# A change to a kernel

A Trainium2 kernel in raw Bass. Each change is traced through the code before it is run; then its result is given, and at the end why.

## The inputs

From the reference program:

~~~python
kernel_name = 'mk_xattn_seq_d4_seqx_r4_e2b37e'
~~~

The reference program's inputs, by name, type and shape:

~~~text
x: float32 [2, 1024, 256]
ctx_1024: float32 [2, 77, 256]
itok_BxS_0_255: int32 [2, 1024]
mask_Bx1x1xS2_if1: int32 [2, 1, 1, 77]
L0_xattn_w_qkv: float32 [256, 768]
L0_xattn_b_qkv: float32 [768]
L0_xattn_w_ckv: float32 [256, 512]
L0_xattn_b_ckv: float32 [512]
L0_xattn_g1: float32 [256]
L0_xattn_be1: float32 [256]
L0_xattn_g2: float32 [256]
L0_xattn_be2: float32 [256]
L0_xattn_gf: float32 [256]
L0_xattn_bf: float32 [256]
L0_xattn_w1: float32 [256, 1024]
L0_xattn_b1: float32 [1024]
L0_xattn_w2: float32 [1024, 256]
L0_xattn_b2: float32 [256]
L1_xattn_Wq: float32 [3, 256, 256]
L1_xattn_bq: float32 [3, 256]
L1_xattn_Wk: float32 [3, 256, 256]
L1_xattn_bk: float32 [3, 256]
L1_xattn_Wv: float32 [3, 256, 256]
L1_xattn_bv: float32 [3, 256]
L1_xattn_gamma: float32 [3, 256]
L1_xattn_beta: float32 [3, 256]
L1_xattn_Wff: float32 [3, 256, 256]
L1_xattn_bff: float32 [3, 256]
L2_xattn_gamma_q: float32 [256]
L2_xattn_gamma_kv: float32 [256]
L2_xattn_Wq: float32 [256, 256]
L2_xattn_Wk: float32 [256, 256]
L2_xattn_Wv: float32 [256, 256]
L2_xattn_Wo: float32 [256, 256]
L3_xattn_wv: float32 [16, 16]
L3_xattn_wk: float32 [16, 16]
L3_xattn_wq: float32 [16, 16]
L3_xattn_w_out: float32 [256, 256]
L3_xattn_b_out: float32 [256]
L3_xattn_g1: float32 [256]
L3_xattn_beta1: float32 [256]
L3_xattn_w_ff1: float32 [256, 1024]
L3_xattn_b_ff1: float32 [1024]
L3_xattn_w_ff2: float32 [1024, 256]
L3_xattn_b_ff2: float32 [256]
L3_xattn_g2: float32 [256]
L3_xattn_beta2: float32 [256]
~~~

## The kernel

This version passes the check below. Parts that the changes do not touch are left out, as marked.

~~~python
from contextlib import ExitStack
import concourse.bass as bass
from concourse import mybir
F32 = mybir.dt.float32
F32R = mybir.dt.float32r
BF16 = mybir.dt.bfloat16
I32 = mybir.dt.int32
ALU = mybir.AluOpType
ACT = mybir.ActivationFunctionType
AX = mybir.AxisListType
ds = bass.ds
B, T, D, F, SC = 2, 1024, 256, 1024, 77
P = 128
TOK = B * T
NT = TOK // P
TB = T // P
CH = 512
NC = TOK // CH
KT = D // P
# ... lines 20 to 22 left out
COLS = {"L0q": 0, "L0k": 2, "L0c": 4, "L0f": 6, "L1q": 14, "L1k": 20, "L3f": 26, "g1": 34, "be1": 36,
        "gf": 38, "bf": 40, "gamma": 42, "beta": 48, "gq": 54, "L3g1": 56, "L3beta1": 58}
NCOLS = 60
# ... lines 26 to 32 left out
M_ROWS = 3
SEMAPHORES = 45
class LoadSems:
    def __init__(self, s):
        (self.x, self.w0, self.w1a, self.w1b, self.w1c, self.w2, self.w3, self.ctx, self.masks, self.cleared,
         self.out) = s[0:11]
        self.x_chunks = s[11:15]
class NormSems:
    def __init__(self, s):
        self.step, self.var_ready, self.std_ready, self.scale_ready, self.normed, self.weighted, self.finished = s
class TurnSems:
    def __init__(self, s):
        self.turned, self.taken = s
class SquareSems:
    def __init__(self, s):
        self.product2, self.taken2 = s
class FeedForwardSems:
    def __init__(self, s):
        self.hid_product, self.hid_ready, self.hid_high, self.hid_split, self.hid_used, self.added, \
            self.x_high, self.x_split = s
class SplitSems:
    def __init__(self, s):
        self.w_high, self.w_low = s
class ProjectSems:
    def __init__(self, s):
        self.product, self.left, self.second_part, self.v_product, self.first_part = s
class StoreSems:
    def __init__(self, s):
        self.parts, self.values, self.split, self.v_taken = s[0:6], s[6:11], s[11], s[12]
class AttentionSems:
    def __init__(self, s):
        (self.s_ready, self.p_ready, self.gated, self.pv_tile, self.copied, self.chunk_ready, self.chunk_free,
         self.max_ready, self.max_split, self.cleared, self.summed, self.denominated, self.tile_summed,
         self.denominators_copied, self.first_rows) = s[0:15]
        self.loaded = s[15:22]
        self.rows_sent = s[22:25]
        self.triangle, self.second_summed = s[25:27]
class WindowSems:
    def __init__(self, s):
        (self.ctx_moments, self.ctx_rooted, self.ctx_scaled, self.ctx_turned, self.ctx_taken, self.kv_product,
         self.kv_copied, self.kv_split, self.moments, self.rooted, self.scaled, self.turned, self.taken, self.q_product,
         self.q_taken, self.k_gathered, self.k_used, self.v_gathered, self.v_taken, self.weighed, self.summed,
         self.o_turned, self.o_taken, self.o_product, self.added, self.ctx_weighted) = s
class QuerySems:
    def __init__(self, s):
        (self.x_turned, self.x_taken, self.product, self.rounded, self.taken, self.split, self.v_product, self.v_taken,
         self.v_stored) = s
class HotSems:
    def __init__(self, s):
# ... lines 82 to 88 stand in the diff
         self.v_ready, self.encoded, self.keyed, self.diagonal, self.scored, self.centred, self.raised, self.summed,
         self.weighed, self.p_turned, self.p_taken, self.valued, self.added) = s[0:20]
        self.stored, self.v_stored = s[20:24], s[24:28]
class FeatureItem:
    def __init__(self, mms, n, func, bias, reverse, dst):
        self.mms, self.n, self.func, self.bias, self.reverse, self.dst = mms, n, func, bias, reverse, dst
class ValueItem:
    def __init__(self, mms, p, row, g, dst):
        self.mms, self.p, self.row, self.g, self.dst = mms, p, row, g, dst
class KeyTile:
    def __init__(self, c, kind, j, diag, q0, first, last, index):
        self.c, self.kind, self.j, self.diag, self.q0 = c, kind, j, diag, q0
        self.first, self.last, self.index = first, last, index
class Attention:
    def __init__(self, dh, n, ctx, self_keys, causal, window, scale, masked, query_mask):
        self.dh, self.n, self.ctx, self.self, self.causal = dh, n, ctx, self_keys, causal
        self.window, self.scale, self.masked, self.query_mask = window, scale, masked, query_mask
class LayerItems:
    def __init__(self, features, values):
        self.features, self.values = features, values
class Weights:
    def __init__(self, qkv=None, ckv=None, w1=None, w2=None, out=None, bd=None):
        self.qkv, self.ckv, self.w1, self.w2, self.out, self.bd = qkv, ckv, w1, w2, out, bd
# ... lines 112 to 114 left out
def program(nc, ctx, a, out):
    def sb(name, shape, dt=F32):
        return ctx.enter_context(nc.sbuf_tensor(name, shape, dt))
    def lasting(prefix, n):
        return [ctx.enter_context(nc.semaphore(f"{prefix}_{i}")) for i in range(n)]
    sets = [[ctx.enter_context(nc.semaphore(f"set{r}_{i}")) for i in range(SEMAPHORES)] for r in range(3)]
    taken = {}
    def sems(stage, kind, count):
        n = taken.get(stage, 0)
        taken[stage] = n + count
        assert taken[stage] <= SEMAPHORES
        return kind(sets[stage % 3][n:n + count])
# ... lines 127 to 129 left out
    Y = sb("y_tok", [P, NT * D])
    XT = sb("x_feat", [P, NT * D])
    WA = sb("w_even", [P, 6656])
    WB = sb("w_odd", [P, 4096])
    RA = sb("rows_even", [P, len(ROWS_L3) + 1, D])
    RB = sb("rows_odd", [P, len(ROWS_L1), D])
    STK = sb("stacks", [P, 2, 8192], F32R)
    VS = sb("v_group", [P, 2, 1152])
    OT = sb("o_feat", [P, CH])
    OD = sb("o_denom", [64, CH])
    SCR = sb("scratch", [P, CH])
    MB = sb("mask_rows", [P, TOK], BF16)
    COL = sb("cols", [P, NCOLS])
    CTXN = sb("ctx_tok", [P, B, D])
    CTXT = sb("ctx_feat", [P, KT, B * SC])
# ... lines 145 to 150 left out
    ONES = sb("ones", [P, 32])
# ... lines 152 to 157 left out
    NB = sb("minus_mean_rstd", [P, NT])
# ... lines 159 to 166 left out
    KB = sb("key_bias", [P, NT])
# ... lines 168 to 173 left out
    PS = ctx.enter_context(nc.psum_tensor("banks", [P, 8, CH], F32))
    X2 = X[:, :, :].rearrange("p t d -> p (t d)")
    Y3 = Y[:, :].rearrange("p (t d) -> p t d", d=D)
    XTF = XT[:, :].rearrange("p (k n) -> p k n", k=KT)
# ... lines 178 to 202 left out
    W1 = [{n: wview(WB, (l % 2 * 4 + j) * 512, KT, D) for j, n in enumerate("qkvf")} for l in range(3)]
# ... lines 204 to 208 left out
    ld = LoadSems(lasting("load", 15))
# ... lines 210 to 273 left out
    def ln_steps(e, s, src, mode, eps, add=None, weighted=None, arrived=None):
# ... lines 275 to 312 left out
    def ln_vector(e, s, src, mode, eps, add=None, weighted=None, arrived=None):
# ... lines 314 to 328 left out
    def square_root(e, s, c):
        v = slice(4 * c, 4 * c + 4)
        e.wait_ge(s.var_ready, c + 1)
        e.activation(SD[:, v], VE[:, v], ACT.Sqrt).then_inc(s.std_ready, 1)
# ... lines 333 to 338 left out
    def ln_scalar(e, s, src, dst, mode, tn=None, cols=None):
# ... lines 340 to 355 left out
    def take_turned(e, s, c, cols=None):
# ... lines 357 to 366 left out
    def turn_scalar(e, s, cols=None):
        for c in range(NC):
            take_turned(e, s, c, cols)
    def turn_square_tensor(e, tn, sq, w, src, ready=None):
# ... lines 371 to 415 left out
        nf = nv = 0
# ... lines 417 to 439 left out
        last = None
# ... lines 441 to 466 left out
        last = None
# ... lines 468 to 517 left out
    def q_items(b, w, off, dst, bias, func, diag=False):
        its = []
        for half in range(T // CH):
# ... lines 521 to 530 left out
    def c_items(w, off, dst, bias, func, diag=False):
# ... lines 532 to 567 left out
        A = Attention(dh=dh, n=groups, ctx=ctx_keys, self_keys=self_keys, causal=causal, window=window, scale=scale,
                            masked=masked, query_mask=query_mask)
        A.sums = dh == 64 and self_keys
        A.s = sems(stage, AttentionSems, 27)
        A.nh = 4 if dh == 16 else 2
        A.slots = (3 if self_keys else 7) if dh == 16 else (2 if self_keys else 3)
        A.turn = 3
        A.loop = False
        A.ahead = 1 if self_keys else 2
        A.pairs = A.nh // 2
        A.tiles = []
# ... lines 579 to 588 left out
        A.triangles = 0
# ... lines 590 to 592 left out
        A.nt = len(A.tiles)
        A.nt0 = sum(t.c == 0 for t in A.tiles)
        A.steps = A.nt * A.pairs
        A.chunks = []
# ... lines 597 to 604 left out
        A.halved = self_keys and dh == 64
        A.norm, A.twice = norm, twice
        A.halves = [[i for i, (kind, h, of, _) in enumerate(A.chunks)
                     if (kind == "ctx" or of[0][0] < TB // 2) == (c == 0)] for c in range(2)]
        A.outs = ("E",) if dh == 16 else ("D", "E")
        A.parts = 3 if dh == 16 else 2
        A.work = [order(A, r) for r in range(-1, A.n + 1)]
        q_loads, kv_loads = (3, 4 * (ctx_keys + self_keys)) if dh == 16 else (3, 4)
        A.loads = q_loads + kv_loads * self_keys
        if dh == 64 and self_keys:
            A.loads = 4
        A.first_loads = (4 if dh == 16 else 7) * (not self_keys) + 4 * (dh == 64 and self_keys)
        A.constants_kept = constants_kept
        A.first_in_front = dh == 64
        return A
    def order(A, r):
# ... lines 621 to 642 left out
        if r == 0 and A.halved:
            start = A.nt0 - 2
            rest = products(0, A.halves[1])
# ... lines 646 to 651 stand in the diff
                    o[idx].append(x)
        elif r + A.ahead < A.n:
            for x in products(A.ahead):
                o[start + x[2] * (span - start) // len(A.chunks)].append(x)
        o[min(A.nt0 + 1, A.nt)].insert(0, ("C", 0, 0))
        if A.sums:
            o[A.nt0 + 2].append(("B", 0, 0))
        o[min(A.nt0 + 2 + late, A.nt)] += [(w, 0, 0) for w in A.outs]
# ... lines 660 to 665 stand in the diff
        width = [CH - t.q0 for t in A.tiles]
        taken_by = {0: COPIES, 1: OUTPUTS, A.nt0 + 1: COPIES, A.nt0 + 2: OUTPUTS, span: ROWS}
        def room(idx):
            cols = (width[idx] if idx < A.nt else 0) + (width[idx - 1] if idx > 0 else 0)
# ... lines 670 to 672 left out
        total, at, found = sum(room(idx) for _, idx in places), 0, []
        for when, idx in places:
            first, at = at, at + room(idx)
# ... lines 676 to 685 left out
        for items in A.work[r + 1]:
# ... lines 687 to 708 left out
    STK1 = STK[:, :, :].rearrange("p u n -> p (u n)")
# ... lines 710 to 734 left out
    def load_group(e, A, g, u, pieces=(0, 1, 2, 3), cols=slice(0, T)):
# ... lines 736 to 798 left out
        for part in range(A.parts):
# ... lines 800 to 810 left out
        for part in range(A.parts):
# ... lines 812 to 875 left out
    def attention_gpsimd(e, A):
        s = A.s
        for r in range(A.n if A.sums else 0):
            for t in A.tiles:
                e.wait_ge(s.p_ready, r * A.steps + t.index + 1)
# ... lines 881 to 891 left out
    def second_head_vector(e, A, t):
        r = A.n - 1
        e.wait_ge(A.s.p_ready, r * A.steps + t.index + 1)
# ... lines 895 to 901 left out
    def triangle_gpsimd(e, A):
        for g in range(A.n):
            for t in A.tiles:
                for pair in range(A.pairs if t.diag else 0):
                    e.wait_ge(A.s.p_ready, g * A.steps + t.index * A.pairs + pair + 1)
# ... lines 907 to 912 stand in the diff
        if w in "AL":
# ... lines 914 to 916 left out
            kind, h, qt, half = A.chunks[k]
            q, keys = slot16(A, v) if A.dh == 16 else slot64(A, v)[0::2]
            rows = K16 if A.dh == 16 else P
            if kind == "ctx":
                wide = SC if A.dh == 16 else SC + 1
                for j in range(qt):
# ... lines 923 to 927 left out
                    if add_mask:
                        b = (r + dg) // (A.n // B)
                        m = e.matmul(o, IDB[:, :], MB[:, b * SC:(b + 1) * SC], start=False, stop=True,
                                     skip_group_check=True)
            else:
                at = 0
                for qt, half in qt:
                    wide = min(CH, (qt + 1) * P - half * CH) if A.causal else CH
                    k0 = half * CH + (P if A.dh == 16 else 0)
# ... lines 937 to 942 stand in the diff
        else:
            e.wait_ge(s.copied if w == "E" else s.denominators_copied, (i * A.turn + (r + dg)) * 2 + (k + 1))
            rows = OT[:, :] if w == "E" else OD[:, :]
# ... lines 946 to 949 left out
    def attention_tensor(e, A):
# ... lines 951 to 975 left out
        def with_v(t, i, r):
            if t.diag:
                e.wait_ge(s.triangle, ((i * A.turn + r) * A.triangles + t.triangle) * A.pairs)
            else:
                e.wait_ge(s.p_ready, (i * A.turn + r) * A.steps + (t.index + 1) * A.pairs)
# ... lines 981 to 1050 left out
    def norm_vector(e, nm, l, r, idx):
# ... lines 1052 to 1059 left out
        if r == 1 and idx in (1, 4):
            c = idx // 4
            e.wait_ge(nm.normed, c + 1)
            e.tensor_tensor(four(X, c), four(Y3, c), wide(row(RB, ROWS_L1, f"gamma{l}")), ALU.mult).then_inc(nm.weighted, 1)
            e.drain()
            add_bias(c)
    def twice_scalar(e, n2, idx):
        if idx == 5:
            for c in range(NC // B):
                square_root(e, n2, c)
# ... lines 1070 to 1075 stand in the diff
        if idx == 5:
            for c in range(NC // B):
                scaling(e, n2, c)
        if idx in (9, 11):
            c = idx // 2 - 4
            e.wait_ge(n2.normed, 2 * c + 2)
            e.tensor_tensor(four(Y3, c), four(Y3, c), wide(row(RA, ROWS_L0, "g2")), ALU.mult).then_inc(n2.weighted, 2)
            second_moments(e, n2, c)
            variance(e, nf, c)
    def attention_scalar(e, A):
        s = A.s
        def run(i, r):
# ... lines 1088 to 1090 left out
            for t in A.tiles:
                for pair in range(A.pairs):
# ... lines 1093 to 1102 left out
                    else:
                        bias = 0.0
                        if A.masked:
                            b = g // (A.n // B)
                            col = b if t.kind == "ctx" else b * TB + t.j
                            bias = KB[:, col:col + 1]
                        e.activation(dst, PS[:, 2 * (st % 2):2 * (st % 2) + 2, 0:CH - t.q0], ACT.Exp, scale=A.scale,
                                     bias=bias).then_inc(s.p_ready, 1)
                if A.norm is not None and r == A.n // B:
# ... lines 1112 to 1117 stand in the diff
        maxp = MXP[:, 0:A.nh * TB * 3].rearrange("p (h t s) -> p h t s", h=A.nh, t=TB)
        maxf = MXP[:, 0:A.nh * TB * 3].rearrange("p (h s) -> p h s", s=3)
        kind, h, qt, half = A.chunks[i]
# ... lines 1121 to 1123 left out
        if kind == "ctx":
# ... lines 1125 to 1131 left out
            e.tensor_reduce(maxf[:, h:h + qt, 2], src, AX.X, ALU.max).then_inc(s.chunk_free, 1)
        elif A.masked:
            qt, half = qt[0]
            k0 = g // (A.n // B) * T + half * CH
            e.tensor_tensor_reduce(scratch, PS[:, bank, :], MB[:, k0:k0 + CH], 1.0, LOWEST, ALU.add, ALU.max,
                                   maxp[:, h, qt, half:half + 1]).then_inc(s.chunk_free, 1)
        else:
# ... lines 1139 to 1148 left out
            m.then_inc(s.chunk_free, 1)
# ... lines 1150 to 1170 left out
    def attention_vector(e, A):
# ... lines 1172 to 1198 left out
        def output(w, n, bank, g, c):
            if w == "D":
                den = PS[:, bank, 0:256].rearrange("p (j h w) -> p j h w", j=4, h=2)[:, :, :, 0]
                reciprocal(den, g, c).then_inc(s.chunk_free, 1)
# ... lines 1203 to 1212 left out
            e.tensor_tensor(dst, o[:, :, :, 0:A.dh], rc, ALU.mult).then_inc(s.chunk_free, 1)
        def run(i, r):
# ... lines 1215 to 1222 left out
            for idx, items in enumerate(numbered(A, i, r)):
# ... lines 1224 to 1226 left out
                for w, dg, k, n, bank in items:
                    if w == "C":
# ... lines 1229 to 1234 stand in the diff
                        e.tensor_copy(OD[:, :], PS[0:64, 5, :]).then_inc(s.denominators_copied, 1)
                        continue
# ... lines 1237 to 1242 stand in the diff
                        split_max((r + dg) % 3, bank)
                    else:
                        output(w, n, bank, g + dg, k)
                if A.sums and r == A.n - 1 and idx < A.nt:
                    second_head_vector(e, A, A.tiles[idx])
                if A.norm is not None and r >= A.n // B:
                    norm_vector(e, *A.norm, r - A.n // B, idx)
                if A.twice is not None and r == A.n - 1:
# ... lines 1251 to 1294 stand in the diff
            e.wait_ge(s.hid_split, i + 1)
            if i == 0:
                e.wait_ge(sp.w_low, 2)
            if m == 0:
                need(e, s.added, 2 * (c - 1))
# ... lines 1300 to 1308 stand in the diff
            if i < n:
                hidden(i)
# ... lines 1311 to 1317 stand in the diff
            m = i % MT_F
# ... lines 1319 to 1330 stand in the diff
        e.wait_ge(s.hid_used, (c + 1) * MT_F)
# ... lines 1332 to 1337 left out
    def take_alone(e, s, c, k, bank, cols):
        e.wait_ge(s.turned, KT * c + k + 1)
        scale, bias = cols or (None, None)
        e.activation(XTF[:, k, c * CH:(c + 1) * CH], PS[:, bank, :], ACT.Identity,
                     scale=1.0 if scale is None else COL[:, scale + k:scale + k + 1],
                     bias=0.0 if bias is None else COL[:, bias + k:bias + k + 1]).then_inc(s.taken, 1)
# ... lines 1344 to 1358 left out
    def scaling(e, s, c):
        v = slice(4 * c, 4 * c + 4)
        e.wait_ge(s.std_ready, c + 1)
        e.reciprocal(RS[:, v], SD[:, v])
        e.drain()
        e.scalar_tensor_tensor(NB[:, v], MV[:, v, 0], -1.0, RS[:, v], ALU.mult, ALU.mult).then_inc(s.scale_ready, 1)
    def normalise_pair(e, s, c, h, src, dst):
        e.wait_ge(s.scale_ready, c + 1)
        for t in range(4 * c + 2 * h, 4 * c + 2 * h + 2):
            z = e.activation(dst[:, t, :], src[:, t, :], ACT.Identity, scale=RS[:, t:t + 1], bias=NB[:, t:t + 1])
        z.then_inc(s.normed, 1)
    def gain_pair(e, s, c, h, g, dst):
        e.wait_ge(s.normed, 2 * c + h + 1)
        v = slice(4 * c + 2 * h, 4 * c + 2 * h + 2)
        e.tensor_tensor(dst[:, v, :], Y3[:, v, :], g.unsqueeze(1).broadcast_to([P, 2, D]), ALU.mult).then_inc(s.weighted, 1)
# ... lines 1374 to 1405 stand in the diff
                square_root(e, nf, c + 1)
            if m in (0, 4) and c + 2 < NC:
                normalise_pair(e, n2, c + 2, m // 4, X, Y3)
            if m in (2, 3) and c + 1 < NC:
# ... lines 1410 to 1417 stand in the diff
        moments(e, c, X)
        variance(e, n2, c)
    def second_moments(e, n2, c):
# ... lines 1421 to 1440 stand in the diff
                variance(e, nf, c + 1)
            if m == 1 and c == 0:
                add_row_to(e, 0, b2)
            if m == 1 and 0 < c < NC - 1:
                scaling(e, nf, c + 1)
            if m == 3 and c > 0:
                add_sums(e, s, c - 1)
# ... lines 1448 to 1465 stand in the diff
        zeros_gpsimd(e, zs)
    def last_ffn_tensor(e, s, sp, to, sq, nm, tz):
# ... lines 1468 to 1494 left out
        e.wait_ge(sq.taken2, 2 * NC)
# ... lines 1496 to 1509 stand in the diff
        for h in range(2):
            normalise_pair(e, nm, 0, h, X, Y3)
        take_out(3)
# ... lines 1513 to 1520 stand in the diff
            if m in (0, 1) and c + 1 < NC:
                e.wait_ge(sq.product2, 2 * c + 4)
# ... lines 1523 to 1529 stand in the diff
                normalise_pair(e, last, c - 1, 0, X, Y3)
            if m == 2 and c > 1:
# ... lines 1532 to 1538 stand in the diff
        def projected(c):
# ... lines 1540 to 1557 left out
        scaling(e, nm, 0)
# ... lines 1559 to 1565 stand in the diff
        def between(c, m):
# ... lines 1567 to 1571 left out
            if m == 4 and c > 0:
                moments(e, c - 1, X)
# ... lines 1574 to 1580 stand in the diff
                scaling(e, last, c - 1)
# ... lines 1582 to 1584 left out
            if m == 5 and c + 1 < NC:
# ... lines 1586 to 1592 stand in the diff
        for k in range(2):
# ... lines 1594 to 1608 left out
        v = slice(4 * c + 2, 4 * c + 4)
# ... lines 1610 to 1619 stand in the diff
                    gain_pair(e, nm, c + 1, h, r3("g1"), X)
# ... lines 1621 to 1666 left out
    WF = WA
    KBD = WF[:, 0:616].rearrange("p (m b n) -> p m b n", m=KT, b=B)
    NK = 4 * SC + 1
    REP = WF[:, 640:640 + KT * B * NK].rearrange("p (k b n) -> p k b n", k=KT, b=B)
    VB = WF[:, 640:640 + 768].rearrange("p (b j n) -> p b j n", b=B, j=3)
    PTURN = WF[:, 1408:1408 + 768].rearrange("p (s j n) -> p s j n", s=2, j=3)
    QT = WF[:, 2560:2560 + 2048].rearrange("p (s m n) -> p s m n", s=2, m=KT)
    DM = MB[:, 1424:1424 + 616].rearrange("p (b n) -> p b n", b=B)
    PROB = [SCR[:, 0:NK], OT[:, 0:NK]]
    KROWS = 103
# ... lines 1677 to 1681 left out
    def context_prepare_gpsimd(e):
        fill(e, KBD, 0.0)
        fill(e, REP[:, :, :, 4 * SC:NK], 0.0)
# ... lines 1685 to 1723 stand in the diff
                        pattern=[[0, B], [-gap, 3], [0, 64]], channel_multiplier=-1)
        e.affine_select(out=other, in_=other, compare_op=ALU.is_ge, fill=0.0, base=-SC,
                        pattern=[[0, B], [gap, 3], [0, 64]], channel_multiplier=1)
    def zeros_vector(e, s):
        e.tensor_reduce(KC[0:SC, :], CTXN[0:SC, :, :], AX.X, ALU.add)
        e.drain()
        e.tensor_scalar(KZ[0:SC, 0:B], KC[0:SC, :], 0.0, None, ALU.is_equal).then_inc(s.zeros_found, 1)
    def zeros_gpsimd(e, s):
        e.wait_ge(s.zeros_found, 1)
# ... lines 1733 to 1740 left out
        items = [x for row in numbered(A, 0, -1) for x in row]
# ... lines 1742 to 1745 left out
        def add(table, key, use=True):
# ... lines 1747 to 1900 left out
        def take(kind, c, cols=None):
# ... lines 1902 to 2590 left out
    turn = lambda n: sems(n, TurnSems, 2)
    sq = lambda n: sems(n, SquareSems, 2)
    ff = lambda n: sems(n, FeedForwardSems, 8)
# ... lines 2594 to 2596 left out
    ly = [sems(5 + 2 * l, LayerSems, 28) for l in (0, 1)]
    ln02, ln0f = ln(4), ln(4)
    at0 = attention(3, 16, 8, ctx_keys=True, self_keys=True, causal=True, scale=0.25, twice=(ln02, ln0f))
    at3 = attention(11, 16, 8, ctx_keys=True, scale=0.0625, masked=True)
# ... lines 2601 to 2607 stand in the diff
# ... lines 2608 to 2610 left out
    ff0, ff3 = ff(4), ff(12)
    sp0, sp3 = sems(4, SplitSems, 2), sems(12, SplitSems, 2)
    W0_FF, W3_FF = WA[:, 2560:6656], WA[:, 0:4096]
# ... lines 2614 to 2628 left out
        items1.append(LayerItems(features=[q[2 * c:2 * c + 2] + k[2 * c:2 * c + 2] for c in range(NC)],
                                 values=[v[4 * c:4 * c + 4] for c in range(NC)]))
# ... lines 2631 to 2635 left out
    col = lambda scale, bias, l=0: (COLS[scale] + 2 * l, None if bias is None else COLS[bias] + 2 * l)
    block = ctx.enter_context(nc.Block())
    @block.sync
    def _(e):
# ... lines 2640 to 2642 left out
        e.wait_ge(ld.w0, 48)
# ... lines 2644 to 2658 left out
        e.wait_ge(ld.w1c, 96)
# ... lines 2660 to 2665 left out
        e.dma_start(IDX, a["idx"].rearrange("b t -> (b t)").partition_broadcast(P)).then_inc(ld.masks, 16)
        nxt()
        e.wait_ge(ld.w2, 64)
        e.wait_ge(ld.w3, 16 * W3_LOADS)
# ... lines 2670 to 2674 left out
        for c in range(NC - 1):
            e.wait_ge(ln3o.finished, c + 1)
            e.dma_start(o[:, 4 * c:4 * c + 4, :], X[:, 4 * c:4 * c + 4, :]).then_inc(ld.out, 16)
        for k in range(2):
            e.wait_ge(ln3o.finished, NC + k)
            v = slice(NT - 4 + 2 * k, NT - 2 + 2 * k)
            e.dma_start(o[:, v, :], X[:, v, :]).then_inc(ld.out, 16)
        e.wait_ge(ld.out, 16 * (NC + 1))
    @block.gpsimd
    def _(e):
# ... lines 2685 to 2689 left out
        nxt()
# ... lines 2691 to 2697 stand in the diff
        e.memset(WA[:, 4608:4992], 0.0).then_inc(ld.cleared, 1)
# ... lines 2699 to 2714 left out
    def _(e):
# ... lines 2716 to 2718 left out
        turn_tensor(e, tn0, tokens(Y3), ln0.normed)
        nxt()
        project_tensor(e, p0, sections0)
# ... lines 2722 to 2728 stand in the diff
        attention_tensor(e, at1[1])
# ... lines 2730 to 2742 left out
    def _(e):
# ... lines 2744 to 2746 left out
        ln_scalar(e, ln0, X, Y3, "layer", tn0, col("g1", "be1"))
        nxt()
        project_scalar(e, p0, sections0)
# ... lines 2750 to 2756 stand in the diff
# ... lines 2757 to 2786 left out
    def _(e):
        nxt = lambda: next_stage(e, "vector")
        nxt()
        ln_vector(e, ln0, X, "layer", 1e-5, arrived=ld.x_chunks)
        nxt()
        project_vector(e, p0, sections0)
# ... lines 2793 to 2799 stand in the diff
# ... lines 2800 to 2818 left out
    cols = lambda v: v.reshape(-1, P).T
# ... lines 2820 to 2849 left out
~~~

## The check

Each version is built for the chip and then run in the instruction-level simulator with its race detector on. The run must end, and the outputs must be finite and agree with the reference within bounds. A version can fail by a data race, a semaphore race, a deadlock, NaN or inf, wrong values, a read of memory that it has not written, or a refusal by the build. The simulator fills memory that was never written with NaN and refuses most reads of bytes that still belong to an earlier tile.

## Change 1, to the kernel above

~~~diff
--- before.py
+++ after.py
@@ -82,7 +82,7 @@
         self.squared, = s
 class ContextSems:
     def __init__(self, s):
-        self.key_product, self.keys_ready, self.value_product, self.values_ready, self.zeros_found = s
+        self.zeros_found, self.prepared = s
 class LayerSems:
     def __init__(self, s):
         (self.turned, self.taken, self.f_product, self.f_taken, self.split, self.v_product, self.v_taken,
@@ -646,6 +646,9 @@
             for k, x in enumerate(rest):
                 o[k * (start - (A.dh == 64)) // len(rest)].append(x)
             o[start - (A.dh == 64)].append(("M", 0, 0))
+        if A.causal and r == A.n - 1:
+            for idx, k in CONTEXT_AT.items():
+                o[idx].append(("K", 0, k))
         if A.causal:
             for dg in (1, 2):
                 for idx, x in causal_places(A, r, dg, products(dg), span):
@@ -660,6 +663,10 @@
         if A.ahead == 1 and r + 1 < A.n:
             o[span] = m + o[span]
         return o
+    CONTEXT_AT = {2: 0, 3: 1, 8: 2}
+    MOMENTS_AT = 12
+    WEIGHTS_HIGH_AT = {0: 0, 1: 1, 2: 2, 3: 3, 10: 4, 11: 5, 12: 6, 13: 7}
+    WEIGHTS_LOW_BEHIND = {4: (0, 1), 7: (2, 3), 9: (4,), 11: (5,), 13: (6, 7)}
     def causal_places(A, r, dg, items, span):
         if r + dg >= A.n:
             return []
@@ -907,6 +914,9 @@
                     p = PB[:, t.index % 2, pair, :, 0:P]
                     e.affine_select(out=p, in_=p, compare_op=ALU.is_ge, fill=0.0, base=0, pattern=[[0, 2], [1, P]],
                                     channel_multiplier=-1).then_inc(A.s.triangle, 1)
+                if g == A.n - 1:
+                    for i in WEIGHTS_LOW_BEHIND.get(t.index, ()):
+                        split_low_part(e, sp0, FIRST_PARTS, W0_FF, i)
     def attention_chunk(e, A, w, dg, k, n, bank, i, r):
         s = A.s
         need(e, s.chunk_free, n - 1)
@@ -937,6 +947,10 @@
                     m = e.matmul(PS[:, bank, at:at + wide], q[0:rows, h, qt * P:(qt + 1) * P],
                                  keys[0:rows, h, k0:k0 + wide], start=True, stop=True, skip_group_check=True)
                     at += wide
+        elif w == "K":
+            if k == 0:
+                e.wait_ge(cx.prepared, 1)
+            m = context_keys_tensor(e, bank) if k == 0 else context_values_tensor(e, k - 1, bank)
         elif w == "M":
             e.wait_ge(s.max_ready, i * A.turn + (r + dg + 1 + A.halved - k))
             m = e.transpose(PS[0:A.nh * TB, bank, 0:P], MX[:, 0:A.nh * TB], ID[:, :])
@@ -1070,6 +1084,9 @@
         if 6 <= idx < 10:
             normalise_pair(e, n2, (idx - 6) // 2, idx % 2, X, Y3)
     def twice_vector(e, n2, nf, idx):
+        if idx == MOMENTS_AT:
+            e.drain()
+            attention_moments(e, n2, 2)
         if idx in (1, 3):
             e.drain()
             attention_moments(e, n2, idx // 2)
@@ -1112,6 +1129,17 @@
                     norm_scalar(e, A.norm[0], t.index)
                 if A.twice is not None and r == A.n - 1:
                     twice_scalar(e, A.twice[0], t.index)
+                    if t.index in WEIGHTS_HIGH_AT:
+                        if WEIGHTS_HIGH_AT[t.index] == 0:
+                            e.wait_ge(ld.w1c, 32)
+                        split_high_part(e, sp0, FIRST_PARTS, W0_FF, WEIGHTS_HIGH_AT[t.index])
+            if A.twice is not None and r == A.n - 1:
+                n2, nf = A.twice
+                for c in range(NC // B):
+                    square_root(e, nf, c)
+                square_root(e, n2, 2)
+                for h in range(2):
+                    normalise_pair(e, nf, 0, h, Y3, Y3)
         each_step(A, e, run)
     def maximum_part(e, A, i, n, bank, g, scratches, last):
         s = A.s
@@ -1229,6 +1257,11 @@
                         last = A.nt0 if k == 0 else A.nt
                         e.wait_ge(s.pv_tile, (g + dg) * A.nt + last)
                         e.tensor_copy(OT[:, :], PS[:, 4 + k if A.dh == 16 else 4, :]).then_inc(s.copied, 1)
+                        if A.twice is not None and r == A.n:
+                            n2, nf = A.twice
+                            for c in range(NC // B):
+                                scaling(e, nf, c)
+                            scaling(e, n2, 2)
                         continue
                     if w == "B":
                         e.wait_ge(s.denominated, 2 * (g + dg) + k + 1)
@@ -1237,6 +1270,9 @@
                     e.wait_ge(s.chunk_ready, n + 1)
                     if w in "AL":
                         part_of_max(k, n, bank, g + dg, w == "L")
+                    elif w == "K":
+                        m = context_keys_vector(e, bank) if k == 0 else context_values_vector(e, k - 1, bank)
+                        m.then_inc(s.chunk_free, 1)
                     elif w == "M":
                         if A.halved and (r, dg) == (0, 0):
                             e.wait_ge(s.first_rows, 16 * A.parts * A.nh)
@@ -1251,44 +1287,59 @@
                     twice_vector(e, *A.twice, idx)
         each_step(A, e, run)
     HID = [SCR[:, :], OT[:, :]]
-    W_H, W_L = (STK1[:, 4096 * i:4096 * (i + 1)] for i in range(2))
-    XH, XL = (STK1[:, 8192 + 2048 * i:8192 + 2048 * (i + 1)].rearrange("p (s k n) -> p s k n", s=2, k=KT) for i in range(2))
-    HID_H, HID_L = (STK1[:, 12288 + 2048 * i:12288 + 2048 * (i + 1)].rearrange("p (s n) -> p s n", s=4) for i in range(2))
+    class Parts:
+        def __init__(self, w_high, w_low, x, hid):
+            self.w_high, self.w_low = STK1[:, w_high:w_high + 4096], STK1[:, w_low:w_low + 4096]
+            self.x_high, self.x_low = (STK1[:, at:at + 2048].rearrange("p (s k n) -> p s k n", s=2, k=KT)
+                                       for at in (x, x + 2048))
+            self.hid_high, self.hid_low = (STK1[:, at:at + 2048].rearrange("p (s n) -> p s n", s=4) for at in (hid, hid + 2048))
+    FIRST_PARTS, LAST_PARTS = Parts(0, 12288, 8192, 4096), Parts(0, 4096, 8192, 12288)
     MT_F = F // P
-    def split_high(e, s, w, half):
+    def split_high(e, s, L, w, half):
         for i in range(4 * half, 4 * half + 4):
             a = slice(CH * i, CH * (i + 1))
-            h = e.activation(W_H[:, a], w[:, a], ACT.Copy)
+            h = e.activation(L.w_high[:, a], w[:, a], ACT.Copy)
         h.then_inc(s.w_high, 1)
-    def split_low(e, s, w, half):
+    def split_high_part(e, s, L, w, i):
+        a = slice(CH * i, CH * (i + 1))
+        h = e.activation(L.w_high[:, a], w[:, a], ACT.Copy)
+        if i % 4 == 3:
+            h.then_inc(s.w_high, 1)
+    def split_low_part(e, s, L, w, i):
+        e.wait_ge(s.w_high, i // 4 + 1)
+        a = slice(CH * i, CH * (i + 1))
+        h = e.tensor_tensor(L.w_low[:, a], w[:, a], L.w_high[:, a].bitcast(F32), ALU.subtract)
+        if i % 4 == 3:
+            h.then_inc(s.w_low, 1)
+    def split_low(e, s, L, w, half):
         e.wait_ge(s.w_high, half + 1)
         for i in range(4 * half, 4 * half + 4):
             a = slice(CH * i, CH * (i + 1))
-            h = e.tensor_tensor(W_L[:, a], w[:, a], W_H[:, a].bitcast(F32), ALU.subtract)
+            h = e.tensor_tensor(L.w_low[:, a], w[:, a], L.w_high[:, a].bitcast(F32), ALU.subtract)
         h.then_inc(s.w_low, 1)
-    def split_tokens_scalar(e, s, tn, c, k):
+    def split_tokens_scalar(e, s, L, tn, c, k):
         e.wait_ge(tn.taken, KT * c + k + 1)
         need(e, s.hid_product, (c - 1) * MT_F)
-        e.activation(XH[:, c % 2, k], XTF[:, k, c * CH:(c + 1) * CH], ACT.Copy).then_inc(s.x_high, 1)
-    def split_tokens_vector(e, s, c, k):
+        e.activation(L.x_high[:, c % 2, k], XTF[:, k, c * CH:(c + 1) * CH], ACT.Copy).then_inc(s.x_high, 1)
+    def split_tokens_vector(e, s, L, c, k):
         e.wait_ge(s.x_high, KT * c + k + 1)
-        e.tensor_tensor(XL[:, c % 2, k], XTF[:, k, c * CH:(c + 1) * CH], XH[:, c % 2, k].bitcast(F32), ALU.subtract)\
+        e.tensor_tensor(L.x_low[:, c % 2, k], XTF[:, k, c * CH:(c + 1) * CH], L.x_high[:, c % 2, k].bitcast(F32), ALU.subtract)\
             .then_inc(s.x_split, 1)
-    def ffn_tensor(e, s, sp, between):
-        w1h, w1l = (w[:, 0:2048].rearrange("p (k n) -> p k n", k=KT) for w in (W_H, W_L))
-        w2h, w2l = (w[:, 2048:4096].rearrange("p (m n) -> p m n", m=MT_F) for w in (W_H, W_L))
+    def ffn_tensor(e, s, L, sp, between):
+        w1h, w1l = (w[:, 0:2048].rearrange("p (k n) -> p k n", k=KT) for w in (L.w_high, L.w_low))
+        w2h, w2l = (w[:, 2048:4096].rearrange("p (m n) -> p m n", m=MT_F) for w in (L.w_high, L.w_low))
         def hidden(i):
             c, m = divmod(i, MT_F)
             need(e, s.hid_high, i - 2)
             if i == 0:
                 e.wait_ge(sp.w_low, 1)
-            if m == 0:
-                e.wait_ge(s.x_split, KT * (c + 1))
             ms = slice(m * P, (m + 1) * P)
             for k in range(KT):
-                for w, x in ((w1h, XH), (w1h, XL), (w1l, XH)):
+                if m == 0:
+                    e.wait_ge(s.x_split, KT * c + k + 1)
+                for w, x in ((w1h, L.x_high), (w1h, L.x_low), (w1l, L.x_high)):
                     mm = e.matmul(PS[:, i % 3, :], w[:, k, ms], x[:, c % 2, k, :],
-                                  start=k == 0 and w is w1h and x is XH, stop=k == KT - 1 and w is w1l)
+                                  start=k == 0 and w is w1h and x is L.x_high, stop=k == KT - 1 and w is w1l)
             mm.then_inc(s.hid_product, 1)
         def second(i):
             c, m = divmod(i, MT_F)
@@ -1300,9 +1351,9 @@
             for t in range(4):
                 o = PS[:, 4 + 2 * (c % 2) + t // 2, t % 2 * D:(t % 2 + 1) * D]
                 ts = slice(t * P, (t + 1) * P)
-                for h, w in ((HID_H, w2h), (HID_H, w2l), (HID_L, w2h)):
-                    mm = e.matmul(o, h[:, i % 4, ts], w[:, m, :], start=m == 0 and t % 2 == 0 and h is HID_H and w is w2h,
-                                  stop=m == MT_F - 1 and h is HID_L, skip_group_check=True)
+                for h, w in ((L.hid_high, w2h), (L.hid_high, w2l), (L.hid_low, w2h)):
+                    mm = e.matmul(o, h[:, i % 4, ts], w[:, m, :], start=m == 0 and t % 2 == 0 and h is L.hid_high and w is w2h,
+                                  stop=m == MT_F - 1 and h is L.hid_low, skip_group_check=True)
             mm.then_inc(s.hid_used, 1)
         n = NC * MT_F
         for i in range(n + 3):
@@ -1311,7 +1362,7 @@
                 between(*divmod(i, MT_F))
             if i >= 3:
                 second(i - 3)
-    def ffn_scalar(e, s, func, col, between):
+    def ffn_scalar(e, s, L, func, col, between):
         for i in range(NC * MT_F):
             e.wait_ge(s.hid_product, i + 1)
             need(e, s.hid_split, i - 1)
@@ -1319,12 +1370,12 @@
             bias = COL[:, col + m:col + m + 1]
             e.activation(HID[i % 2], PS[:, i % 3, :], func, bias=bias).then_inc(s.hid_ready, 1)
             need(e, s.hid_used, i - 3)
-            e.activation(HID_H[:, i % 4, :], PS[:, i % 3, :], func, bias=bias).then_inc(s.hid_high, 1)
+            e.activation(L.hid_high[:, i % 4, :], PS[:, i % 3, :], func, bias=bias).then_inc(s.hid_high, 1)
             between(*divmod(i, MT_F))
-    def ffn_vector(e, s, between):
+    def ffn_vector(e, s, L, between):
         for i in range(NC * MT_F):
             e.wait_ge(s.hid_high, i + 1)
-            e.tensor_tensor(HID_L[:, i % 4, :], HID[i % 2], HID_H[:, i % 4, :].bitcast(F32), ALU.subtract)\
+            e.tensor_tensor(L.hid_low[:, i % 4, :], HID[i % 2], L.hid_high[:, i % 4, :].bitcast(F32), ALU.subtract)\
                 .then_inc(s.hid_split, 1)
             between(*divmod(i, MT_F))
     def add_sums(e, s, c):
@@ -1374,32 +1425,21 @@
     def bias_added(e, s, c, dst, r):
         e.wait_ge(s.weighted, 2 * c + 2)
         e.tensor_tensor(four(dst, c), four(dst, c), wide(r), ALU.add).then_inc(s.finished, 1)
-    def first_ffn_tensor(e, s, sp, cs, nf, tn):
+    def first_ffn_tensor(e, s, sp, nf, tn):
         def turn_one(c, k):
             e.wait_ge(nf.normed, 2 * c + 2)
             turn_alone(e, tn, c, k, 3, KT * c + k, Y3)
-        context_tensor(e, cs)
         for k in range(KT):
             turn_one(0, k)
-        e.wait_ge(cs.keys_ready, 1)
-        e.wait_ge(cs.values_ready, B)
         def between(c, m):
             if m in (4, 6) and c + 1 < NC:
                 turn_one(c + 1, m // 2 - 2)
-        ffn_tensor(e, s, sp, between)
-    def first_ffn_scalar(e, s, sp, cs, n2, nf, tn):
+        ffn_tensor(e, s, FIRST_PARTS, sp, between)
+    def first_ffn_scalar(e, s, n2, nf, tn):
         cols = (COLS["gf"], COLS["bf"])
-        split_high(e, sp, W0_FF, 0)
-        for c in range(NC // B):
-            square_root(e, nf, c)
-        square_root(e, n2, 2)
-        for h in range(2):
-            normalise_pair(e, nf, 0, h, Y3, Y3)
-        context_keys_scalar(e, cs)
-        context_values_scalar(e, cs)
         for k in range(KT):
             take_alone(e, tn, 0, k, 3, cols)
-            split_tokens_scalar(e, s, tn, 0, k)
+            split_tokens_scalar(e, s, FIRST_PARTS, tn, 0, k)
         square_root(e, n2, 3)
         def between(c, m):
             if m == 1 and 0 < c < NC - 1:
@@ -1410,8 +1450,8 @@
                 normalise_pair(e, nf, c + 1, m - 2, Y3, Y3)
             if m in (5, 6) and c + 1 < NC:
                 take_alone(e, tn, c + 1, m - 5, 3, cols)
-                split_tokens_scalar(e, s, tn, c + 1, m - 5)
-        ffn_scalar(e, s, ACT.Gelu, COLS["L0f"], between)
+                split_tokens_scalar(e, s, FIRST_PARTS, tn, c + 1, m - 5)
+        ffn_scalar(e, s, FIRST_PARTS, ACT.Gelu, COLS["L0f"], between)
     def attention_moments(e, n2, c):
         e.tensor_tensor(four(X, c), four(X, c), four(Y3, c), ALU.add)
         e.drain()
@@ -1421,20 +1461,11 @@
         bias_added(e, n2, c, Y3, row(RA, ROWS_L0, "be2"))
         e.drain()
         moments(e, c, Y3)
-    def first_ffn_vector(e, s, sp, zs, n2, nf):
+    def first_ffn_vector(e, s, zs, n2, nf):
         b2 = row(RA, ROWS_L0, "b2")
-        attention_moments(e, n2, 2)
-        for c in range(NC // B):
-            scaling(e, nf, c)
-        e.wait_ge(sp.w_high, 1)
-        for i in range(4, 8):
-            a = slice(CH * i, CH * (i + 1))
-            h = e.tensor_copy(W_H[:, a], W0_FF[:, a])
-        h.then_inc(sp.w_high, 1)
-        scaling(e, n2, 2)
         attention_moments(e, n2, 3)
         for k in range(KT):
-            split_tokens_vector(e, s, 0, k)
+            split_tokens_vector(e, s, FIRST_PARTS, 0, k)
         scaling(e, n2, 3)
         def between(c, m):
             if m == 0 and 0 < c < NC - 1:
@@ -1448,18 +1479,16 @@
             if m == 4 and c + 1 < NC:
                 add_row_to(e, c + 1, b2)
             if m in (6, 7) and c + 1 < NC:
-                split_tokens_vector(e, s, c + 1, m - 6)
+                split_tokens_vector(e, s, FIRST_PARTS, c + 1, m - 6)
             if m == 7 and c + 2 < NC:
                 second_moments(e, n2, c + 2)
             if m == 2 and c == 0:
                 zeros_vector(e, zs)
-        ffn_vector(e, s, between)
+        ffn_vector(e, s, FIRST_PARTS, between)
         add_sums(e, s, NC - 1)
-    def first_ffn_gpsimd(e, sp, cs, zs, n2):
+    def first_ffn_gpsimd(e, zs, n2):
         g2 = row(RA, ROWS_L0, "g2")
-        for half in range(2):
-            split_low(e, sp, W0_FF, half)
-        context_gpsimd(e, cs)
+        context_gpsimd(e)
         for c in range(B, NC):
             for h in range(2):
                 gain_pair(e, n2, c, h, g2, Y3)
@@ -1496,14 +1525,14 @@
         def between(c, m):
             if m in (2, 4) and c + 1 < NC:
                 turn_z(c + 1, m // 2 - 1)
-        ffn_tensor(e, s, sp, between)
+        ffn_tensor(e, s, LAST_PARTS, sp, between)
     def last_ffn_scalar(e, s, sp, to, sq, nm, tz, last):
         cols = (COLS["L3g1"], COLS["L3beta1"])
         def take_out(c):
             for k in range(KT):
                 take_alone(e, to, c, k, k, None)
         take_out(0)
-        split_high(e, sp, W3_FF, 0)
+        split_high(e, sp, LAST_PARTS, W3_FF, 0)
         take_out(1)
         square_root(e, nm, 0)
         take_out(2)
@@ -1513,8 +1542,8 @@
         for k in range(KT):
             e.wait_ge(sq.product2, 2)
             take_alone(e, tz, 0, k, 3, cols)
-            split_tokens_scalar(e, s, tz, 0, k)
-        split_high(e, sp, W3_FF, 1)
+            split_tokens_scalar(e, s, LAST_PARTS, tz, 0, k)
+        split_high(e, sp, LAST_PARTS, W3_FF, 1)
         for c in range(1, NC):
             square_root(e, nm, c)
         def between(c, m):
@@ -1523,7 +1552,7 @@
                 normalise_pair(e, nm, c + 1, m, X, Y3)
             if m in (3, 5) and c + 1 < NC:
                 take_alone(e, tz, c + 1, m // 2 - 1, 3, cols)
-                split_tokens_scalar(e, s, tz, c + 1, m // 2 - 1)
+                split_tokens_scalar(e, s, LAST_PARTS, tz, c + 1, m // 2 - 1)
             if m == (6 if c < NC - 1 else 5) and c > 0:
                 square_root(e, last, c - 1)
             if m == (7 if c < NC - 1 else 6) and c > 0:
@@ -1532,7 +1561,7 @@
                 normalise_pair(e, last, c - 2, 1, X, Y3)
             if m == 7 and c == NC - 1:
                 normalise_pair(e, last, c - 1, 1, X, Y3)
-        ffn_scalar(e, s, ACT.Relu, COLS["L3f"], between)
+        ffn_scalar(e, s, LAST_PARTS, ACT.Relu, COLS["L3f"], between)
         square_root(e, last, NC - 1)
         normalise_pair(e, last, NC - 1, 1, X, Y3)
     def last_ffn_vector(e, s, sq, nm, last):
@@ -1559,7 +1588,7 @@
         projected(1)
         projected(2)
         for k in range(KT):
-            split_tokens_vector(e, s, 0, k)
+            split_tokens_vector(e, s, LAST_PARTS, 0, k)
         projected(3)
         for c in range(1, NC):
             scaling(e, nm, c)
@@ -1574,7 +1603,7 @@
                 if c == NC - 1:
                     variance(e, last, c - 1)
             if m in (4, 6) and c + 1 < NC:
-                split_tokens_vector(e, s, c + 1, m // 2 - 2)
+                split_tokens_vector(e, s, LAST_PARTS, c + 1, m // 2 - 2)
             if m == 5 and 0 < c < NC - 1:
                 variance(e, last, c - 1)
             if m == (6 if c < NC - 1 else 5) and c > 0:
@@ -1586,7 +1615,7 @@
                 add_row_to(e, c + 1, r3("bff2"))
             if m == 7 and c > 1:
                 bias_added(e, last, c - 2, X, r3("beta2"))
-        ffn_vector(e, s, between)
+        ffn_vector(e, s, LAST_PARTS, between)
         bias_added(e, last, NC - 2, X, r3("beta2"))
         c = NC - 1
         e.wait_ge(s.hid_used, NC * MT_F)
@@ -1610,10 +1639,10 @@
         e.tensor_tensor(X[:, v, :], X[:, v, :], r3("beta2").unsqueeze(1).broadcast_to([P, 2, D]), ALU.add)\
             .then_inc(last.finished, 1)
     def last_ffn_gpsimd(e, sp, nm, last):
-        split_low(e, sp, W3_FF, 0)
+        split_low(e, sp, LAST_PARTS, W3_FF, 0)
         for h in range(2):
             gain_pair(e, nm, 0, h, r3("g1"), X)
-        split_low(e, sp, W3_FF, 1)
+        split_low(e, sp, LAST_PARTS, W3_FF, 1)
         for c in range(NC):
             if c + 1 < NC:
                 for h in range(2):
@@ -1685,39 +1714,36 @@
         for k in range(KT):
             e.tensor_copy(REP[:, k, :, 0:4 * SC].rearrange("p b (h n) -> p b h n", h=4),
                           CTXT[:, k, :].rearrange("p (b n) -> p b n", b=B).unsqueeze(2).broadcast_to([P, B, 4, SC]))
-    def context_tensor(e, s):
+        e.drain().then_inc(cx.prepared, 1)
+    def context_keys_tensor(e, bank):
         e.wait_ge(ld.w1a, 80)
         for m in range(KT):
             for k in range(KT):
-                mm = e.matmul(PS[:, m, 0:B * SC], W1[0]["k"][:, k, m * P:(m + 1) * P], CTXT[:, k, :],
-                              start=k == 0, stop=k == KT - 1)
-        mm.then_inc(s.key_product, 1)
+                mm = e.matmul(PS[:, bank, B * SC * m:B * SC * (m + 1)], W1[0]["k"][:, k, m * P:(m + 1) * P], CTXT[:, k, :],
+                              start=k == 0, stop=k == KT - 1, skip_group_check=True)
+        return mm
+    def context_values_tensor(e, b, bank):
         ones, bias = ONES_ROW[0:1, 0:KROWS], row(RB, ROWS_L1, "bv0")
-        for b in range(B):
-            for j in range(3):
-                cols = slice(64 * j, 64 * j + P)
-                o = PS[0:KROWS, 4 + b, j * P:(j + 1) * P]
-                for k in range(KT):
-                    e.matmul(o, REP[:, k, b, KROWS * j:KROWS * (j + 1)], W1[0]["v"][:, k, cols], start=k == 0, stop=False,
-                             skip_group_check=True)
-                mm = e.matmul(o, ones, bias[0:1, cols], start=False, stop=True, skip_group_check=True)
-        mm.then_inc(s.value_product, 1)
-    def context_keys_scalar(e, s):
-        e.wait_ge(s.key_product, 1)
+        for j in range(3):
+            cols = slice(64 * j, 64 * j + P)
+            o = PS[0:KROWS, bank, j * P:(j + 1) * P]
+            for k in range(KT):
+                e.matmul(o, REP[:, k, b, KROWS * j:KROWS * (j + 1)], W1[0]["v"][:, k, cols], start=k == 0, stop=False,
+                         skip_group_check=True)
+            mm = e.matmul(o, ones, bias[0:1, cols], start=False, stop=True, skip_group_check=True)
+        return mm
+    def context_keys_vector(e, bank):
         for m in range(KT):
             for h in range(2):
                 rows = slice(64 * h, 64 * h + 64)
                 at = COLS["L1k"] + m
-                last = e.activation(KBD[rows, m, :, SC * h:SC * (h + 1)],
-                                    PS[rows, m, 0:B * SC].rearrange("p (b n) -> p b n", b=B), ACT.Relu, bias=COL[rows, at:at + 1])
-        last.then_inc(s.keys_ready, 1)
-    def context_values_scalar(e, s):
-        e.wait_ge(s.value_product, 1)
-        for b in range(B):
-            e.activation(VB[0:KROWS, b], PS[0:KROWS, 4 + b, 0:3 * P].rearrange("p (j n) -> p j n", j=3), ACT.Relu)\
-                .then_inc(s.values_ready, 1)
-    def context_gpsimd(e, s):
-        e.wait_ge(s.values_ready, B)
+                last = e.tensor_scalar(KBD[rows, m, :, SC * h:SC * (h + 1)],
+                                       PS[rows, bank, B * SC * m:B * SC * (m + 1)].rearrange("p (b n) -> p b n", b=B),
+                                       COL[rows, at:at + 1], 0.0, ALU.add, ALU.max)
+        return last
+    def context_values_vector(e, b, bank):
+        return e.tensor_scalar(VB[0:KROWS, b], PS[0:KROWS, bank, 0:3 * P].rearrange("p (j n) -> p j n", j=3), 0.0, None, ALU.max)
+    def context_gpsimd(e):
         own, other = (VB[0:KROWS, :, :, 64 * i:64 * (i + 1)] for i in range(2))
         gap = KROWS - SC
         e.affine_select(out=own, in_=own, compare_op=ALU.is_ge, fill=0.0, base=SC - 1,
@@ -2601,7 +2627,7 @@
     p0, stored0 = project(2), sems(3, StoreSems, 13)
     part_stored, value_stored = stored0.parts, stored0.values
     wd, hot, wq = sems(10, WindowSems, 26), sems(9, HotSems, 1), sems(10, QuerySems, 9)
-    cx = sems(4, ContextSems, 5)
+    cx = sems(4, ContextSems, 2)
     ln0 = ln(1)
     ln3, ln3o = ln(12), ln(12)
     tn0, tn0c, tn0f = turn(1), turn(1), turn(4)
@@ -2691,7 +2717,7 @@
         context_prepare_gpsimd(e)
         triangle_gpsimd(e, at0)
         nxt()
-        first_ffn_gpsimd(e, sp0, cx, cx, ln02)
+        first_ffn_gpsimd(e, cx, ln02)
         nxt()
         layer_gpsimd(e, ly[0], ln1[0], 0, True, at1[1])
         nxt()
@@ -2722,7 +2748,7 @@
         nxt()
         attention_tensor(e, at0)
         nxt()
-        first_ffn_tensor(e, ff0, sp0, cx, ln0f, tn0f)
+        first_ffn_tensor(e, ff0, sp0, ln0f, tn0f)
         nxt()
         layer_tensor(e, ly[0], ln1[0], 0, True, items1[0], at1[1])
         nxt()
@@ -2750,7 +2776,7 @@
         nxt()
         attention_scalar(e, at0)
         nxt()
-        first_ffn_scalar(e, ff0, sp0, cx, ln02, ln0f, tn0f)
+        first_ffn_scalar(e, ff0, ln02, ln0f, tn0f)
         nxt()
         layer_scalar(e, ly[0], ln1[0], 0, True)
         nxt()
@@ -2793,7 +2819,7 @@
         nxt()
         attention_vector(e, at0)
         nxt()
-        first_ffn_vector(e, ff0, sp0, cx, ln02, ln0f)
+        first_ffn_vector(e, ff0, cx, ln02, ln0f)
         nxt()
         layer_vector(e, ly[0], ln1[0], 0, True, items1[0], at1[1])
         nxt()
~~~

### Trace

1. Diff in order.
- `ContextSems` shrinks to `zeros_found, prepared`.
- `order` adds three `("K", 0, k)` items in the last round, from `CONTEXT_AT = {2: 0, 3: 1, 8: 2}`.
- `triangle_gpsimd` adds low weight parts; `attention_chunk` adds K products.
- `twice_vector` adds moments at 12. `attention_scalar` adds high weight parts behind `ld.w1c >= 32`, roots and normalising. `attention_vector` adds scalings and K evacuation.
- `Parts` moves the STK1 regions: first w_high 0, hid 4096, x 8192, w_low 12288. The last feed-forward keeps its old offsets.
- `hidden` waits per k on `x_split`.
- Stage 4 loses its context products and weight work. The context functions become per-item, evacuating on Vector. `context_prepare_gpsimd` ends in a drain that raises `prepared`. Calls and counts follow.

2. Names and counts. `CONTEXT_AT` is bound after `def order`, but `at0` is built much later, so it exists. `cx` is bound before the Block. `w_high` gets increments at parts 3 and 7, from idx 3 and idx 13, giving 2. `w_low` gets increments at parts 3 and 7, from idx 7 and 13, giving 2. `ffn_tensor` waits for 1 and 2. These agree.

3. Does the low part deadlock against Scalar? At t.index 4 GpSimd waits `w_high >= 1`, raised after tile 3's exponentials. At index 9 part 4 waits `w_high >= 2`, raised only after tile 13. GpSimd visits the tiles in order and must still raise `triangle` for any later diagonal tile. `i // 4 + 1` for i=4 is 2. The question is whether a later diagonal mask lies behind this. With T=1024 and chunks of 512, the tiles are probably one context tile and 4 self tiles for c=0, then one context tile and 8 self tiles for c=1: 14 tiles, indices 0 to 13. The tile order is in lines 579 to 588, left out. `WEIGHTS_LOW_BEHIND` is read through `t.index` for every t in `A.tiles`.

4. Following that further: Scalar reaches part 7 at index 13 once `s_ready` for tile 13 arrives. Tensor issues scores ahead of products with V, but `with_v` on a diagonal tile waits for `triangle`. If diagonals of c=1 come at 10 to 13, GpSimd would be stuck at index 9 until Scalar passes 13, while Tensor would be stuck at tile 10's product, as PB has two slots (`t.index % 2`) and Scalar could not write tile 12. That would hang. If diagonals come early in the chunk (for example indices 6 to 9, or 1 to 4), there is no such cycle. Keys {4, 7, 9, 11, 13} do not settle it: split_low_part runs at those indices after the mask loop. Lines 579 to 588, which set the order, are left out, so this remains open and is not counted as certain.

5. Key product. `context_keys_tensor` writes PS[bank, 0:308], waits `ld.w1a >= 80`, and K 0 waits `prepared >= 1`, raised by a drain, which the Trainium skill gives as waiting until the engine is idle. The m=1 group starts in the same bank with `start=True`: it clears written-bits of the bank but not data, and the m=0 group is already complete, so its sums survive. Vector evacuates with `tensor_scalar(..., add, max)`: PSUM input, fp32 SBUF output, scalar from COL; legal. The destination is KBD, WA 0:616.

6. Value products. REP is WF 640 onward, laid out `(k b n)` with B=2 and NK = 4*77+1 = 309:
- k=0,b=0: 640 to 949
- k=0,b=1: 949 to 1258
- k=1,b=0: 1258 to 1567
- k=1,b=1: 1567 to 1876

VB is also based at 640, laid out `(b j n)` with 384 columns a batch: b=0 is 640 to 1024, b=1 is 1024 to 1408. So VB and REP share bytes.

7. Is the sharing still guarded? In the removed code `context_tensor` ran both batches, and only the last matmul did `mm.then_inc(s.value_product, 1)`; `context_values_scalar` waited for that before writing any VB. Now item K 1 (idx 3) multiplies b=0, and its evacuation `context_values_vector(e, 0, bank)` writes `VB[0:103, 0]`, columns 640 to 1023. Item K 2 (idx 8) afterwards issues `REP[:, k, 1, 103*j:103*(j+1)]`. For k=0, j=0 that reads 949 to 1051. Columns 949 to 1023 in partitions 0 to 102 are now rectified values of batch 0, not the context features of batch 1. These are n = 0 to 74, nearly all 77 keys of batch 1's first head.

8. Does anything restore or delay? REP is filled only in `context_prepare_gpsimd`, before `prepared`. No other printed line rewrites it. On Vector, K 1 waits `chunk_ready >= n+1` for its own item only, not for K 2.

9. Is it a race or ordered? `attention_chunk` begins with `need(e, s.chunk_free, n - 1)`. `o[min(A.nt0 + 2 + late, A.nt)]` holds an E item, at idx 7 if nt0 is 5 and late is 0. It takes a number between K 1 and K 2, so K 2's need covers K 1's `chunk_free`. The E item also waits `s.copied`, raised by Vector's OT copy, queued after K 1's evacuation; the Trainium skill gives Vector's queue as strict FIFO. The clobbering write then precedes the read in order, so the simulator would see a definite overwrite, with finite written data. The numbering lines 687 to 708 are left out; if no such item falls between, this need would not cover K 1's `chunk_free`.

10. Size of the error: batch 1, head 0 value rows for keys 0 to 74 lose 103 of 256 feature terms and gain unrelated ones. They feed layer 1's cross-attention through VB[.,1]. This is far beyond rounding.

11. STK1 regions. Last group's slot is v = 7 % 3 = 1, while w_high lies at column 0 and w_low at 12288; `slot16` is left out, so overlap cannot be computed. `ld.w1c >= 32` guards W0_FF, but its DMA issue lines are left out. The x parts at 8192 are first written in stage 4. The `x_split` wait per k reaches KT*c+2 on the last k, the same total as before.

12. Weighing: the hang in step 4 and the slot overlap depend on left-out lines. The REP/VB overwrite follows from printed offsets and from idx 3 preceding idx 8, on every schedule that honours the chunk order. The forecast is finite, wrong values; an unordered pair reported as a race is second.

Verdict before the run: it gives wrong values (chance of passing: 6 in 100).

### Result

The version deadlocked.

~~~text
DeadlockException: Deadlock detected!
simulate(): machine quiescent with 50 timeline(s) still parked — deadlock:
  core 0 I-11192: parked on SemWait { wait: SyncWait { sync_type: semaphore, id: 100, ant_name: Some("set0_0"), wait_mode: sem_ge_imm, wait_value: Some(223), wait_reg: None }, receive_overhead_ns: 4 }
  core 0 I-1129: parked on SemWait { wait: SyncWait { sync_type: semaphore, id: 171, ant_name: Some("set1_26"), wait_mode: sem_ge_imm, wait_value: Some(2), wait_reg: None }, receive_overhead_ns: 35 }
  core 0 I-14307: parked on SemWait { wait: SyncWait { sync_type: semaphore, id: 103, ant_name: Some("set0_3"), wait_mode: sem_ge_imm, wait_value: Some(112), wait_reg: None }, receive_overhead_ns: 7 }
[cut]
~~~

## Trying a fix

Steps 3 and 4 describe this hang: `set1_26` (`w_high`) at 2 is GpSimd, `set0_0` (`s_ready`) at 223 is Scalar before tile 13; the list is cut. A repair must signal each high part, since part 4 needs no later one. Steps 6 and 7's REP/VB overlap needs batch-major REP.

~~~diff
--- before.py
+++ after.py
@@ -1303,9 +1303,7 @@
     def split_high_part(e, s, L, w, i):
         a = slice(CH * i, CH * (i + 1))
-        h = e.activation(L.w_high[:, a], w[:, a], ACT.Copy)
-        if i % 4 == 3:
-            h.then_inc(s.w_high, 1)
+        e.activation(L.w_high[:, a], w[:, a], ACT.Copy).then_inc(s.w_high, 1)
     def split_low_part(e, s, L, w, i):
-        e.wait_ge(s.w_high, i // 4 + 1)
+        e.wait_ge(s.w_high, i + 1)
         a = slice(CH * i, CH * (i + 1))
         h = e.tensor_tensor(L.w_low[:, a], w[:, a], L.w_high[:, a].bitcast(F32), ALU.subtract)
@@ -1697,5 +1695,5 @@
     KBD = WF[:, 0:616].rearrange("p (m b n) -> p m b n", m=KT, b=B)
     NK = 4 * SC + 1
-    REP = WF[:, 640:640 + KT * B * NK].rearrange("p (k b n) -> p k b n", k=KT, b=B)
+    REP = WF[:, 640:640 + KT * B * NK].rearrange("p (b k n) -> p k b n", k=KT, b=B)
     VB = WF[:, 640:640 + 768].rearrange("p (b j n) -> p b j n", b=B, j=3)
     PTURN = WF[:, 1408:1408 + 768].rearrange("p (s j n) -> p s j n", s=2, j=3)
~~~

Low part 4 behind tile 9 then waits only for `w_high >= 5`, raised after tile 10's exponentials, so GpSimd can go on to later masks. Batch 1 of REP starts at column 1258, above all of batch 0's VB; batch 1's VB ends at 1408 and touches only consumed REP. Left are the stack slots, the removed `values_ready` wait before `affine_select`, and the permuted access pattern, none of them settled by printed lines. A pass is more likely than not. Chance of passing: 73 in 100.

The patched version passed the check.

The pass shows that with one signal a part the last round ends and the outputs hold. Both hunks ran together, so neither is proven alone: the batch-major REP was never tested without the other, and the old layout's wrong values were never seen. The wait is cured without added order, and every placement of the change is kept. The sentence that a repair must signal each high part is too strict: low parts 4 and 5 placed behind tile 13's mask would also leave no mask behind the wait. Batch-major `REP` is likewise one way out of the overlap, not the only one. The patched version was not run on a chip.

## Why change 1 failed

Each engine takes its instructions in order, as the code's waits assume, so a wait woven into its loop needs an increment that does not depend on that engine's later work. Before the change both halves of the low parts stood in stage 4, in `first_ffn_gpsimd`, with no mask behind them to hold back. A chip would hang too, since the waits are real semaphores.

The trace in hindsight. Step 4 built this kind of cycle, then set it aside as "this remains open and is not counted as certain". The printed lines already showed part 4's wait needing part 7, four tiles later; a diagonal beyond 9 whose product Tensor must issue before tile 13's scores then closes the circle. The tile order is left out and the message list is cut, so which diagonal it is, and Tensor's wait for it, are inferred from the two parked engines and from the patch that passed. Step 2's "These agree" compared totals, not places.

Step 4's example, diagonals at 10 to 13 with Scalar held before tile 12, is not what the run shows: Scalar passed tile 12, so the block likely lies at a diagonal later than 10.

Step 12 misranked. Wrong values show only when a run ends, so a hang in the same round pre-empts them.

The `REP`/`VB` overwrite of steps 6 to 8 holds on the printed offsets, though no run shows its effect. In the patched version batch 1 of `REP` starts at column 1258, beyond batch 0's `VB`, so the overwrite is gone.

To carry over. When a helper's waits are woven into an engine's loop, check that the increment each one needs does not itself depend, through any other engine, on that engine's later steps; matching totals do not show this. Weigh a possible hang by how likely it is, and remember that if it happens it comes before wrong values that need the run to finish.
